# A change to a kernel

A Trainium2 kernel in raw Bass. Each change is traced through the code before it is run; then its result is given, and at the end why.

## The inputs

From the reference program:

~~~python
kernel_name = 'mk_macaron_d4_jaxref_r8_e0c879'
~~~

The reference program's inputs, by name, type and shape:

~~~text
L0_attn_x: float32 [32, 256, 128]
L0_attn_A: float32 [64, 64]
L0_attn_Bw: float32 [64, 128]
L0_attn_Bb: float32 [64]
L0_attn_Cw: float32 [128, 64]
L0_attn_Cb: float32 [128]
L0_attn_Dw: float32 [128, 128]
L0_attn_Db: float32 [128]
L0_attn_W_ih: float32 [384, 128]
L0_attn_b_ih: float32 [384]
L0_attn_W_hh: float32 [384, 128]
L0_attn_b_hh: float32 [384]
L0_attn_proj_w: float32 [128, 128]
L0_attn_proj_b: float32 [128]
L0_attn_gate_w: float32 [2, 128]
L0_attn_gate_b: float32 [2]
L0_ffn_W1: float32 [128, 512]
L0_ffn_b1: float32 [512]
L0_ffn_quantum_phases: float32 [512]
L0_ffn_quantum_weights_real: float32 [512]
L0_ffn_quantum_weights_imag: float32 [512]
L0_ffn_W2: float32 [512, 128]
L0_ffn_b2: float32 [128]
L1_attn_Wq: float32 [128, 128]
L1_attn_Wk: float32 [128, 128]
L1_attn_Wv: float32 [128, 256]
L1_attn_Wg: float32 [128, 256]
L1_attn_Wgk: float32 [128, 4]
L1_attn_bgk: float32 [4]
L1_attn_Wo: float32 [256, 128]
L1_attn_gnorm_w: float32 [64]
L1_ffn_gate_w: float32 [128, 8]
L1_ffn_gate_b: float32 [8]
L1_ffn_W1: float32 [8, 128, 512]
L1_ffn_b1: float32 [8, 512]
L1_ffn_W2: float32 [8, 512, 128]
L1_ffn_b2: float32 [8, 128]
L2_attn_in_proj_w: float32 [384, 128]
L2_attn_in_proj_b: float32 [384]
L2_attn_out_w: float32 [128, 128]
L2_attn_out_b: float32 [128]
L2_ffn_gate_w: float32 [16, 128]
L2_ffn_w_gate: float32 [16, 128, 64]
L2_ffn_w_up: float32 [16, 128, 64]
L2_ffn_w_down: float32 [16, 64, 128]
L2_ffn_ws_gate: float32 [128, 128]
L2_ffn_ws_up: float32 [128, 128]
L2_ffn_ws_down: float32 [128, 128]
L3_attn_Wq: float32 [128, 128]
L3_attn_bq: float32 [128]
L3_attn_Wk: float32 [128, 128]
L3_attn_bk: float32 [128]
L3_attn_Wv: float32 [128, 128]
L3_attn_bv: float32 [128]
L3_attn_Wg: float32 [128, 128]
L3_attn_bg: float32 [128]
L3_attn_Wo: float32 [128, 128]
L3_attn_bo: float32 [128]
L3_attn_gamma: float32 [128]
L3_attn_beta: float32 [128]
L3_ffn_moe_router: float32 [128, 8]
L3_ffn_moe_w13: float32 [8, 128, 512]
L3_ffn_moe_w2: float32 [8, 256, 128]
~~~

## The kernel

This version passes the check below. Parts that the changes do not touch are left out, as marked.

~~~python
import math
from contextlib import ExitStack, contextmanager
import numpy as np
import concourse.bass as bass
from concourse import mybir
ALU = mybir.AluOpType
ACT = mybir.ActivationFunctionType
F32 = mybir.dt.float32
BF16 = mybir.dt.bfloat16
I32 = mybir.dt.int32
F32R = mybir.dt.float32r
AX_X = mybir.AxisListType.X
P = 128
D = 128
TILE = 512
SEQ = 256
EPS = 1e-5
LOWEST = -3.0e38
def super_steps(eng, steps, body):
    body(0, True, False)
    with eng.Fori(1, steps - 1) as s:
        body(s, False, False)
    body(steps - 1, False, True)
def each_step(eng, steps, body):
    for s in range(steps):
        body(s, s == 0, s == steps - 1)
class Moe:
    def __init__(self, experts, groups, group, up, softmax_all, gate, gate_w, gate_b=None, up_w=None, down_w=None,
                 bias=None, bias_down=None, sel=None, rev=None, at=None, margin_after=1,
                 at_update=1, lead=None, buffers=4,
                 deep=False):
        self.experts, self.groups, self.group, self.up, self.softmax_all = experts, groups, group, up, softmax_all
        self.gate, self.gate_w, self.gate_b, self.up_w, self.down_w = gate, gate_w, gate_b, up_w, down_w
        self.bias, self.bias_down, self.sel, self.rev = bias, bias_down, sel, rev
# ... lines 35 to 40 stand in the diff
def inverse_root(dv, v, y, a, step, T, done):
    def chain(ins, k):
        ins.then_inc(step, 1)
        yield
        dv.wait_ge(step, T * INVERSE_ROOT_STEPS + k + 2)
# ... lines 46 to 48 left out
        yield from chain(dv.scalar_tensor_tensor(out=a, in0=a, scalar=-0.5, in1=v, op0=ALU.mult, op1=ALU.mult), 3 * n + 2)
# ... lines 50 to 53 left out
INVERSE_ROOT_STEPS = 10
class Norm:
    def __init__(self, sb, ones, ident, ps, sg, N):
        self.ones, self.ident, self.ps, self.sg = ones, ident, ps[:, 0:N], sg
        self.blocks, self.rows = max(1, N // P), min(N, P)
        self.xc, self.sq = sb("xc", [P, N]), sb("sq", [P, N])
        self.v, self.y, self.a = (sb(n, [self.rows, self.blocks]) for n in ("var", "root", "root_a"))
    def mean(self, pe, cols):
        pe.matmul(self.ps, self.ones[:, :], cols, start=True, stop=True).then_inc(self.sg["mean_ready"], 1)
    def centre(self, dv, T, cols):
        dv.wait_ge(self.sg["mean_ready"], T + 1)
        dv.tensor_tensor(self.xc[:, :], cols, self.ps, ALU.subtract).then_inc(self.sg["centred"], 1)
    def centre_view(self, dv, T, cols, view):
        dv.wait_ge(self.sg["mean_ready"], T + 1)
        dv.tensor_tensor(view(self.xc), cols, view(self.ps), ALU.subtract).then_inc(self.sg["centred"], 1)
# ... lines 69 to 71 left out
    def var(self, pe, T):
        pe.wait_ge(self.sg["squared"], T + 1)
        for b in range(self.blocks):
            mm = pe.matmul(self.ps[0:self.rows, b:b + 1], self.sq[:, b * P:b * P + self.rows], self.ones[:, 0:1],
                           start=True, stop=True)
        mm.then_inc(self.sg["var_ready"], 1)
    def root(self, dv, T):
        dv.wait_ge(self.sg["var_ready"], T + 1)
        dv.tensor_scalar(self.v[:, :], self.ps[0:self.rows, 0:self.blocks], EPS, None, ALU.add)\
            .then_inc(self.sg["root_step"], 1)
        yield
        dv.wait_ge(self.sg["root_step"], T * INVERSE_ROOT_STEPS + 1)
        yield from inverse_root(dv, self.v[:, :], self.y[:, :], self.a[:, :], self.sg["root_step"], T, self.sg["root_ready"])
    def root_at_once(self, dv, T):
        for _ in self.root(dv, T):
            pass
    def spread(self, pe, T):
        pe.wait_ge(self.sg["root_ready"], T + 1)
        for b in range(self.blocks):
            mm = pe.matmul(self.ps[:, b * P:b * P + self.rows], self.y[:, b:b + 1].broadcast_to((self.rows, P)),
                           self.ident[0:self.rows, 0:self.rows], start=True, stop=True)
# ... lines 93 to 99 left out
class WideNorm:
    def __init__(self, sb, ones, ps, sg, N):
        self.ones, self.ps, self.sg = ones, ps[:, 0:N], sg
        self.xc, self.sq, self.std, self.inv = sb("xc", [P, N]), sb("sq", [P, N]), sb("std", [P, N]), sb("inv", [P, N])
    def mean(self, pe, cols):
        pe.matmul(self.ps, self.ones[:, :], cols, start=True, stop=True).then_inc(self.sg["mean_ready"], 1)
    def centre(self, dv, T, cols):
        dv.wait_ge(self.sg["mean_ready"], T + 1)
        dv.tensor_tensor(self.xc[:, :], cols, self.ps, ALU.subtract).then_inc(self.sg["centred"], 1)
# ... lines 109 to 111 left out
    def var(self, pe, T):
        pe.wait_ge(self.sg["squared"], T + 1)
        pe.matmul(self.ps, self.ones[:, :], self.sq[:, :], start=True, stop=True).then_inc(self.sg["var_ready"], 1)
    def root(self, ac, T):
        ac.wait_ge(self.sg["var_ready"], T + 1)
        ac.activation(self.std[:, :], self.ps, ACT.Sqrt, bias=self.ones.eps[:, :]).then_inc(self.sg["std_ready"], 1)
# ... lines 118 to 156 left out
HALF = 8
# ... lines 158 to 175 left out
class Rows:
    def __init__(self, sb, moved, disp, ybuf, rev, start_row, tables, tri16):
        self.moved, self.disp, self.ybuf = moved, disp, ybuf
        self.rev, self.start_row, self.tables, self.tri16 = rev, start_row, tables, tri16
# ... lines 180 to 193 left out
        at = 8 * i + 4 * j + c
# ... lines 195 to 204 left out
        at = j * GC + 4 * i + c
# ... lines 206 to 216 left out
def advance_all(steps):
    for _ in steps:
        pass
class Choice:
    def __init__(self, sb, sg, banks, psum, moe, rows, x, g, sq, scratch):
        self.sg, self.moe, self.rows, self.x, self.g, self.E = sg, moe, rows, x, g, moe.E
# ... lines 223 to 237 left out
        at = 2 * (i % 2) * TILE
        return self.psum[:, at:at + 2 * TILE].rearrange("p (b w) -> p b w", b=2)[:, :, 0:2 * (P + self.E)]\
            .rearrange("p b (c w) -> p b c w", c=2)
    def turn(self, pe):
        sg, m = self.sg, self.mask
# ... lines 243 to 250 left out
        tri, one = self.rows.tri16[:, 0:P], self.rows.tri16[:, P:2 * P]
# ... lines 252 to 260 left out
        sg = self.sg
# ... lines 262 to 273 left out
    def choose(self, dv):
        sg, g, E = self.sg, self.g, self.E
# ... lines 276 to 279 left out
        steps = [0]
        def chain(ins):
            steps[0] += 1
            ins.then_inc(sg["step"], 1)
            dv.wait_ge(sg["step"], steps[0])
        def wide(t):
# ... lines 286 to 308 left out
        if self.moe.gate_b is not None:
            chain(dv.tensor_tensor(lg2[:, :, :], self.raw[:, :, :], wide(y), ALU.mult))
            chain(dv.tensor_tensor(lg[:, :, :], lg2[:, :, :], self.moe.gate_b[:, 0:1, :].broadcast_to((P, GC, E)), ALU.add))
        else:
            chain(dv.tensor_tensor(lg[:, :, :], self.raw[:, :, :], wide(y), ALU.mult))
        chain(dv.tensor_reduce(m1[:, :, :], lg[:, :, :], AX_X, ALU.max))
        chain(dv.tensor_tensor(mk[:, :, :], lg[:, :, :], wide(m1), ALU.is_equal))
        chain(dv.tensor_tensor(c1[:, :, :], mk[:, :, :], rev, ALU.mult))
        chain(dv.tensor_reduce(cm[:, :, :], c1[:, :, :], AX_X, ALU.max))
        chain(dv.tensor_tensor(f1[:, :, :], c1[:, :, :], wide(cm), ALU.is_equal))
        chain(dv.scalar_tensor_tensor(out=lg2[:, :, :], in0=f1[:, :, :], scalar=LOWEST, in1=lg[:, :, :],
                                      op0=ALU.mult, op1=ALU.add))
        chain(dv.tensor_reduce(m2[:, :, :], lg2[:, :, :], AX_X, ALU.max))
        dv.tensor_tensor(self.dm[:, :, :], m2[:, :, :], m1[:, :, :], ALU.subtract).then_inc(sg["margin_ready"], 1)
        chain(dv.tensor_tensor(mk[:, :, :], lg2[:, :, :], wide(m2), ALU.is_equal))
        chain(dv.tensor_tensor(c1[:, :, :], mk[:, :, :], rev, ALU.mult))
        chain(dv.tensor_reduce(cm[:, :, :], c1[:, :, :], AX_X, ALU.max))
        chain(dv.tensor_tensor(f2[:, :, :], c1[:, :, :], wide(cm), ALU.is_equal))
# ... lines 327 to 351 left out
        chain(dv.scalar_tensor_tensor(out=rowf[:, :, :], in0=sk[:, :, :], scalar=-float(BLOCK),
                                      in1=start[:, g, :].rearrange("p (k a) -> p k a", a=1), op0=ALU.mult, op1=ALU.add))
        chain(dv.scalar_tensor_tensor(out=rowf[:, :, :], in0=ek[:, :, :], scalar=float(CAP), in1=rowf[:, :, :],
                                      op0=ALU.mult, op1=ALU.add))
# ... lines 356 to 358 left out
def choice_pass(nc, x, banks, psum, moe, rows, sg, tag):
    with ExitStack() as ctx:
# ... lines 361 to 363 left out
        room, at = sb("choice", [P, 7 * GC * moe.E]), [0]
# ... lines 365 to 367 left out
        choice = Choice(sb, sg, banks, psum, moe, rows, x, 0, sq, scratch)
# ... lines 369 to 378 left out
def combine_pass(nc, x, ident, banks, rows, sg, tag, pool_work=None, out=None, stored=None):
    with ExitStack() as ctx:
# ... lines 381 to 396 left out
        def _(dv):
            def update(i):
                dv.wait_ge(sg["corr_turned"], i + 1)
                cols = x[:, (HALF + i) * TILE:(HALF + i + 1) * TILE]
                dv.tensor_tensor(cols, cols, ct_ps[i % 2][:, :], ALU.add).then_inc(sg["x_updated"], 1)
# ... lines 402 to 422 left out
        if out is not None:
            @block.sync
            def _(sp):
                sp.dma_start(out[:, 0:HALF * TILE], x[:, 0:HALF * TILE]).then_inc(stored, 16)
                for i in range(HALF):
                    cols = slice((HALF + i) * TILE, (HALF + i + 1) * TILE)
                    sp.wait_ge(sg["x_updated"], i + 1)
                    sp.dma_start(out[:, cols], x[:, cols]).then_inc(stored, 16)
                sp.wait_ge(stored, 16 * (HALF + 1))
def expert_pass(nc, x, ident, banks, psum, moe, rows, sg, tag):
# ... lines 433 to 443 left out
    with ExitStack() as ctx:
# ... lines 445 to 457 left out
        choice = Choice(sb, sg, banks, psum, moe, rows, x[:, HALF * TILE:2 * HALF * TILE], 1,
# ... lines 459 to 579 left out
        def _(dv):
# ... lines 581 to 624 left out
            choice.choose(dv)
# ... lines 626 to 702 left out
def moe_pass(nc, x, ones, ident, ident16, banks, moe, sg, NT, tag, pool_work=None):
# ... lines 704 to 709 left out
    deep = moe.deep
    ahead = 2 if deep else 1
    steps = 14 + (5 if not moe.softmax_all else 9)
    NB = moe.buffers
    logits_ps = gt_ps[:, 0:4 * E].rearrange("p (b e) -> p b e", b=4)
    at_mean, at_var, at_spread, at_logits, at_turn = moe.at
    first_unit = [moe.group.index(g) for g in range(moe.groups)]
    last_unit = [max(u for u in range(U) if moe.group[u] == g) for g in range(moe.groups)]
    def broadcasts_after(u):
        return [(first_unit[g] < moe.lead[g], g) for g in range(moe.groups) if (first_unit[g] - moe.lead[g]) % U == u]
    with ExitStack() as ctx:
# ... lines 721 to 726 left out
        norm = Norm(sb, ones, ident, banks[0], sg, TILE)
# ... lines 728 to 747 left out
        def _(pe):
# ... lines 749 to 803 left out
            def body(s, first, last):
                for p in range(2):
# ... lines 806 to 808 left out
                    norm_more = not last if deep else more
                    if first and p == 0:
# ... lines 811 to 815 left out
                        if deep:
# ... lines 817 to 822 left out
                        for g in range(moe.groups):
                            if first_unit[g] < moe.lead[g]:
                                broadcast(T, g, p, False)
                    for u in range(U):
                        if more and deep and u == at_logits:
                            logits(T + 1)
                        if norm_more and u == at_mean:
                            if deep:
                                pe.wait_ge(sg["gating_step"], (T + 1) * steps + 1)
                            norm.mean(pe, tile(t + ahead))
                        if norm_more and u == at_var:
                            norm.var(pe, T + ahead)
                        if norm_more and u == at_spread:
                            norm.spread(pe, T + ahead)
                        if more and not deep and u == at_logits:
                            logits(T + 1)
                        if more and u == at_turn:
                            turn(T + 1, T + ahead + 1 if deep and norm_more else None)
# ... lines 841 to 850 left out
            super_steps(pe, NT // 2, body)
        @block.scalar
        def _(ac):
# ... lines 854 to 884 left out
            def body(s, first, last):
                for p in range(2):
                    T = 2 * s + p
                    more = not (last and p == 1)
                    norm_more = not last if deep else more
                    if first and p == 0:
# ... lines 891 to 894 left out
                        if deep:
# ... lines 896 to 898 left out
                    for u in range(U):
                        if more and u == at_logits + moe.margin_after:
                            margin(T + 1)
                        if u + 1 < U:
                            silu(T, u + 1, p, first)
# ... lines 904 to 912 stand in the diff
            super_steps(ac, NT // 2, body)
        @block.gpsimd
        def _(pool):
            work = pool_work(pool) if pool_work else iter(())
            def columns_low(T, p):
# ... lines 918 to 925 left out
            def body(s, first, last):
                for p in range(2):
                    T = 2 * s + p
                    more = not (last and p == 1)
                    norm_more = not last if deep else more
                    if first and p == 0:
                        columns_low(T, p)
                        if deep:
                            columns_low(1, 1)
# ... lines 935 to 941 stand in the diff
        @block.vector
        def _(dv):
            if rows > W3:
                dv.memset(parts[:, :, :], 0.0).then_inc(sg["parts_cleared"], 1)
                dv.wait_ge(sg["parts_cleared"], 1)
            def chain(ins, T, k):
                ins.then_inc(sg["gating_step"], 1)
                yield
                dv.wait_ge(sg["gating_step"], T * steps + k + 1)
            def choose(T):
# ... lines 952 to 1003 left out
            def advance(small, count):
                for _ in range(count):
                    next(small, None)
            def hidden(T, u, p, root, root_count, choice, choice_count):
                n, g = p * U + u, moe.group[u]
                dv.wait_ge(sg["silu_ready"], T * U + u + 1)
                if moe.up:
                    dv.wait_ge(sg["up_ready"], T * U + u + 1)
                    if g is None:
                        dv.tensor_tensor(hid[n % NB][:, :], hid[n % NB][:, :], u_ps[n % 2][:, :], ALU.mult)\
                            .then_inc(sg["hidden_ready"], 1)
                        advance(root, root_count)
                        advance(choice, choice_count)
# ... lines 1017 to 1019 left out
                    advance(root, root_count)
                    advance(choice, choice_count)
# ... lines 1022 to 1025 left out
                advance(root, root_count)
                advance(choice, choice_count)
# ... lines 1028 to 1031 left out
            def update(T, cols):
                dv.wait_ge(sg["down_done"], (T + 1) * U)
                dv.scalar_tensor_tensor(out=cols, in0=y_ps[:, :], scalar=0.5, in1=cols,
                                        op0=ALU.mult, op1=ALU.add).then_inc(sg["x_updated"], 1)
            def per_slot(count, start, end):
                slots = (end - start) * (2 if moe.up else 1)
                return -(-count // slots)
            def body(s, first, last):
                for p in range(2):
# ... lines 1041 to 1043 left out
                    norm_more = not last if deep else more
                    if first and p == 0:
                        norm.centre(dv, T, tile(0))
                        for _ in norm.root(dv, T):
                            pass
                        normalise(T, False)
                        for _ in choose(T):
                            pass
                        if deep:
                            norm.centre(dv, 1, tile(1))
                            for _ in norm.root(dv, 1):
                                pass
# ... lines 1056 to 1075 stand in the diff
            super_steps(dv, NT // 2, body)
TURNS = float(np.float32(0.1 / (2 * np.pi)))
ROUND = 1.5 * 2.0 ** 23
TWO_PI = 6.283184
FFN_SIGNALS = ["h_ready", "phase_ready", "rounded", "fraction_ready", "sine_ready", "mixed", "relu_ready",
               "down_done", "y_read", "x_updated"]
def quantum_constants(nc, w, wide, tag):
    with ExitStack() as ctx:
# ... lines 1084 to 1087 left out
        sg = ctx.enter_context(Signals(nc, tag, ["step", "reduced", "waves"]))
# ... lines 1089 to 1092 left out
        def _(dv):
# ... lines 1094 to 1105 left out
            chain(dv.scalar_tensor_tensor(out=wide["turns"][:, :], in0=b1[:, :], scalar=TURNS, in1=ta[:, :],
# ... lines 1107 to 1118 left out
            chain(dv.tensor_scalar(wide["factor"][:, :], k[:, :], 0.1, None, ALU.mult))
            dv.tensor_scalar(wide["half_b2"][:, :], w["b2"][:, :], 0.5, None, ALU.mult)
# ... lines 1121 to 1125 left out
def ffn_pass(nc, x, ones, ident, banks, w, wide, sg, NT, tag, meanwhile=None, pool_work=None):
    U, HB = 4, 4
    h_ps, v_ps, y_ps = [banks[b] for b in (1, 2, 3, 4)], [banks[5], banks[6]], banks[7]
    with ExitStack() as ctx:
# ... lines 1130 to 1132 left out
        norm = Norm(sb, ones, ident, banks[0], sg, TILE)
# ... lines 1134 to 1137 left out
        if meanwhile:
            block.sync(meanwhile)
        if pool_work:
            @block.gpsimd
            def _(pool):
                advance_all(pool_work(pool))
        def tile(t):
            return x[:, bass.ds(t * TILE, TILE)]
        class Unit:
            def __init__(self, T, p, u, first):
                self.T, self.p, self.u, self.n = T, p, u, p * U + u
                self.past = p * U + u if first else 2 * U
                self.count = T * U + u + 1
# ... lines 1151 to 1157 left out
        def _(pe):
            def up(i):
                if i.u == 0:
                    pe.wait_ge(sg["xn_ready"], i.T + 1)
                if i.past >= HB:
                    pe.wait_ge(sg["mixed"], i.count - HB)
                pe.matmul(h_ps[i.n % HB][:, :], w["w1"][:, i.u, :], xn[i.p][:, :], start=True, stop=True)\
                    .then_inc(sg["h_ready"], 1)
            def down(i):
                if i.u == 0 and i.past >= U:
                    pe.wait_ge(sg["y_read"], i.T)
                pe.wait_ge(sg["relu_ready"], i.count)
                pe.matmul(y_ps[:, :], w["w2"][:, i.u, :], hid[i.n % 2][:, :], start=(i.u == 0), stop=(i.u == U - 1))\
                    .then_inc(sg["down_done"], 1)
            def body(s, first, last):
                for p in range(2):
# ... lines 1174 to 1183 left out
                    for u in range(U):
                        ahead = unit(s, p, u + 3, first, last)
                        if ahead:
                            up(ahead)
# ... lines 1188 to 1195 left out
            super_steps(pe, NT // 2, body)
        @block.scalar
        def _(ac):
            def phase(i):
                ac.wait_ge(sg["h_ready"], i.count)
                if i.past >= 2:
                    ac.wait_ge(sg["fraction_ready"], i.count - 2)
                ac.activation(v_ps[i.n % 2][:, :], h_ps[i.n % HB][:, :], ACT.Identity, scale=TURNS,
                              bias=wide["turns"][:, i.u:i.u + 1]).then_inc(sg["phase_ready"], 1)
            def wave(i):
                ac.wait_ge(sg["fraction_ready"], i.count)
                ac.activation(sine[i.n % 2][:, :], frac[i.n % 2][:, :], ACT.Sin, scale=-TWO_PI)\
                    .then_inc(sg["sine_ready"], 1)
            def relu(i):
                ac.wait_ge(sg["mixed"], i.count)
                if i.past >= 2:
                    ac.wait_ge(sg["down_done"], i.count - 2)
                ac.activation(hid[i.n % 2][:, :], mixed[i.n % 2][:, :], ACT.Relu, bias=w["b1"][:, i.u:i.u + 1])\
                    .then_inc(sg["relu_ready"], 1)
            def halve(T, past):
# ... lines 1216 to 1218 left out
                ac.activation(y_sb[:, :], y_ps[:, :], ACT.Identity, scale=0.5, bias=wide["half_b2"][:, 0:1])\
# ... lines 1220 to 1242 left out
            super_steps(ac, NT // 2, body)
        @block.vector
        def _(dv):
            def fraction(i):
                dv.wait_ge(sg["phase_ready"], i.count)
                dv.tensor_scalar(rnd[i.n % 2][:, :], v_ps[i.n % 2][:, :], ROUND, None, ALU.add)\
                    .then_inc(sg["rounded"], 1)
                dv.wait_ge(sg["rounded"], i.count)
                if i.past >= 2:
                    dv.wait_ge(sg["sine_ready"], i.count - 2)
# ... lines 1253 to 1255 left out
            def mix(i):
                dv.wait_ge(sg["sine_ready"], i.count)
                if i.past >= 2:
                    dv.wait_ge(sg["relu_ready"], i.count - 2)
                dv.scalar_tensor_tensor(out=mixed[i.n % 2][:, :], in0=sine[i.n % 2][:, :],
                                        scalar=wide["factor"][:, i.u:i.u + 1], in1=h_ps[i.n % HB][:, :],
# ... lines 1262 to 1265 left out
            def body(s, first, last):
                for p in range(2):
# ... lines 1268 to 1276 left out
                    root = iter(()) if last else norm.root(dv, T + 2)
                    for u in range(U):
# ... lines 1279 to 1281 left out
                        if u >= 1:
                            for _ in range(2):
                                next(root, None)
                        if next_one:
                            mix(next_one)
                        if u >= 1:
                            for _ in range(2):
                                next(root, None)
# ... lines 1290 to 1294 left out
                        norm.normalise(dv, T + 2, [(xn[p][:, :], whole)])
                if last:
                    update(T)
            super_steps(dv, NT // 2, body)
A3_SIGNALS = ["cleared", "q_ready", "k_ready", "g_ready", "v_ready", "q_kept", "k_kept", "g_kept", "v_kept", "r_cleared",
# ... lines 1300 to 1306 stand in the diff
        def sb(name, shape, dt=F32):
            return ctx.enter_context(nc.sbuf_tensor(f"{tag}_{name}", shape, dt))
        xn = [sb(f"xn{i}", [P, TILE]) for i in range(2)]
        norm = Norm(sb, ones, ident, banks[0], sg, TILE)
        norm2 = Norm(lambda n, sh: sb(n + "2", sh), ones, ident, banks[2], sg2, TILE)
# ... lines 1312 to 1318 left out
        pair_ps = [banks[5], banks[6]]
# ... lines 1320 to 1332 left out
        def _(pe):
# ... lines 1334 to 1342 left out
            def pairs(T, c, n, before):
                out = pair_ps[n % 2]
# ... lines 1345 to 1352 left out
                elif c < LEVELS:
# ... lines 1354 to 1358 left out
                else:
                    pe.wait_ge(sg["factored"], T * 8 + c)
                    for b in range(SEQS):
                        mm = pe.matmul(out[:, b * P:(b + 1) * P], kt[c % 2][:, b * SEQ:b * SEQ + P],
# ... lines 1363 to 1383 left out
            def body(s, first, last):
                for p in range(2):
                    T = 2 * s + p
                    fresh, more = first and p == 0, not (last and p == 1)
                    if fresh:
                        norm.mean(pe, tile(0))
                        norm.var(pe, 0)
                        norm.spread(pe, 0)
# ... lines 1392 to 1397 stand in the diff
                            mean2(T - 1)
                        if not fresh and c == 5:
                            norm2.var(pe, T - 1)
                        if not fresh and c == 6:
                            norm2.spread(pe, T - 1)
# ... lines 1403 to 1414 left out
            super_steps(pe, NT // 2, body)
        @block.scalar
        def _(ac):
            def keep(T, before):
# ... lines 1419 to 1423 left out
                ac.activation(PR[:, :], banks[3][:, :], ACT.Sigmoid, bias=w["bg"][:, 0:1]).then_inc(sg["g_kept"], 1)
# ... lines 1425 to 1441 left out
            super_steps(ac, NT // 2, body)
        @block.gpsimd
        def _(pool):
            work = pool_work(pool) if pool_work else iter(())
# ... lines 1446 to 1448 left out
            def body(s, first, last):
                for p in range(2):
                    T = 2 * s + p
                    pool.wait_ge(sg["r_cleared"], T + 1)
                    pool.wait_ge(sg["g_kept"], T + 1)
                    for m in range(LEVELS - 1):
                        pool.wait_ge(sg["factored"], T * 8 + m + 1)
                        pool.tensor_tensor(half(R, m, 0), half(R, m, 0), half_end(PR, m, 1), ALU.mult)\
                            .then_inc(sg["p_started"], 1)
# ... lines 1458 to 1464 stand in the diff
        @block.vector
        def _(dv):
            dv.wait_ge(ready, 1)
            def clear_r(T, before):
# ... lines 1469 to 1475 left out
            def factor(T, m, before):
                c = m + 1
                if m == 0:
                    dv.wait_ge(sg["q_kept"], T + 1)
                    dv.wait_ge(sg["k_kept"], T + 1)
                    dv.wait_ge(sg["g_kept"], T + 1)
# ... lines 1482 to 1489 left out
            def place(T, c, n):
                dv.wait_ge(sg["pairs_ready"], T * 9 + c + 1)
                src = pair_ps[n % 2]
                if c == 0 and not (isinstance(T, int) and T == 0):
                    dv.wait_ge(sg["o_ready"], T)
                elif 0 < c < LEVELS:
                    dv.wait_ge(sg["placed"], T * 9 + c)
                if c < LEVELS:
# ... lines 1498 to 1500 left out
                elif c < LEVELS:
# ... lines 1502 to 1513 left out
            def finish(T):
                norm2.normalise(dv, T, [(zn[:, :], whole)])
                dv.wait_ge(sg2["xn_ready"], T + 1)
# ... lines 1517 to 1520 left out
            def body(s, first, last):
                for p in range(2):
# ... lines 1523 to 1531 left out
                    for c in range(9):
                        if 1 <= c < LEVELS:
# ... lines 1534 to 1554 left out
            super_steps(dv, NT // 2, body)
A1_SIGNALS = ["q_ready", "k_ready", "logit_ready", "g_ready", "v_ready", "q_kept", "k_kept", "v_kept", "g_kept",
# ... lines 1557 to 1559 left out
def head_gla_pass(nc, x, ones, ident, banks, w, sg, NT, tag, pool_work=None):
    BLK, H, DK, DV = TILE // P, 4, 32, 64
    PAIRS = 4
    WIDE = SEQ + P
    with ExitStack() as ctx:
# ... lines 1565 to 1567 left out
        norm = Norm(sb, ones, ident, banks[0], sg, TILE)
# ... lines 1569 to 1584 left out
        def _(pe):
# ... lines 1586 to 1608 left out
            def spread(T, j):
# ... lines 1610 to 1614 left out
                for c in range(2):
                    b, h = j // 2, 2 * (j % 2) + c
                    out = banks[1 + j % 2][:, c * SEQ:(c + 1) * SEQ]
                    pe.matmul(out, gk[:, 2 * b, h:h + 1].broadcast_to((P, P)), w["tri"][:, :],
                              start=True, stop=False)
                    mm = pe.matmul(out[:, P:SEQ], gk[:, 2 * b + 1, h:h + 1].broadcast_to((P, P)),
                                   w["tri"][:, 0:P], start=False, stop=True)
                mm.then_inc(sg["exponent_spread"], 1)
            def scores(T, j, c):
                b, h, n = j // 2, 2 * (j % 2) + c, 2 * j + c
                rows = slice(DK * h, DK * h + DK)
                if n < 2:
                    pe.wait_ge(sg["g_kept"], 2 * T + n + 1)
                else:
                    pe.wait_ge(sg["pairs_ready"], T * 8 + n - 1)
                at = b * SEQ
                out = banks[3 + n % 2]
                pe.matmul(out[:, 0:SEQ], k[rows, at:at + P], q[rows, at:at + SEQ], start=True, stop=True)
                pe.matmul(out[:, SEQ:WIDE], k[rows, at + P:at + SEQ], q[rows, at + P:at + SEQ],
                          start=True, stop=True).then_inc(sg["qk_ready"], 1)
            def values(T, j, c):
# ... lines 1636 to 1639 left out
                out = banks[5 + j % 2][DV * c:DV * (c + 1), b * SEQ:(b + 1) * SEQ]
                cut = slice(DV * h, DV * (h + 1))
                pe.matmul(out, v[:, 2 * b, cut], pairs[n % 2][:, 0:SEQ], start=True, stop=False)
                pe.matmul(out[:, P:SEQ], v[:, 2 * b + 1, cut], pairs[n % 2][:, SEQ:WIDE], start=False, stop=True)\
# ... lines 1644 to 1693 left out
            super_steps(pe, NT // 2, body)
        @block.scalar
        def _(ac):
# ... lines 1697 to 1708 left out
            def keep_g_v(T, p):
                for c in range(2):
                    ac.wait_ge(sg["g_ready"], 2 * T + c + 1)
                    ac.activation(silu[p][c][:, :], banks[3 + c][:, :], ACT.Silu).then_inc(sg["g_kept"], 1)
# ... lines 1713 to 1717 left out
            def root_mean(T, c):
                ac.wait_ge(sg["ms_ready"], 2 * T + c + 1)
                ac.activation(lms[:, :], banks[7][:, :], ACT.Ln, bias=ones.eps[:, :]).then_inc(sg["log_ms"], 1)
# ... lines 1721 to 1755 left out
            super_steps(ac, NT // 2, body)
        @block.gpsimd
        def _(pool):
            work = pool_work(pool) if pool_work else iter(())
            def mask(T, j):
                pool.wait_ge(sg["exp_ready"], T * PAIRS + j + 1)
                for at in (0, SEQ):
# ... lines 1763 to 1765 left out
            def body(s, first, last):
                for p in range(2):
                    for j in range(PAIRS):
                        mask(2 * s + p, j)
                        next(work, None)
                        next(work, None)
            (each_step if pool_work else super_steps)(pool, NT // 2, body)
            advance_all(work)
        @block.vector
        def _(dv):
# ... lines 1776 to 1792 left out
            def exponent(T, j, before):
# ... lines 1794 to 1796 left out
                for c in range(2):
                    b, h = j // 2, 2 * (j % 2) + c
                    src = banks[1 + j % 2][:, c * SEQ:(c + 1) * SEQ]
                    dv.tensor_scalar(dec[j % 2][:, c, 0:SEQ], src, cum[:, 2 * b, h:h + 1], 0.0,
                                     ALU.subtract, ALU.min)
                    ins = dv.tensor_scalar(dec[j % 2][:, c, SEQ:WIDE], src[:, P:SEQ], cum[:, 2 * b + 1, h:h + 1],
# ... lines 1803 to 1857 left out
            super_steps(dv, NT // 2, body)
# ... lines 1859 to 1861 left out
def window_attention_pass(nc, x, ones, ident, banks, w, twice_bo, sg, NT, tag):
    WIN, SHIFT, H = 64, 32, 8
    PAIRS, WINDOWS = TILE // (2 * WIN), TILE // WIN
    KEPT = SEQ - SHIFT
    with ExitStack() as ctx:
# ... lines 1867 to 1869 left out
        norm = WideNorm(sb, ones, banks[0], sg, TILE)
# ... lines 1871 to 1878 left out
        def tile(t):
            return x[:, bass.ds(t * TILE, TILE)].rearrange("p (b n) -> p b n", n=SEQ)
        def by_seq(tensor):
            return tensor[:, :].rearrange("p (b n) -> p b n", n=SEQ)
        def rolled(out):
            return [(by_seq(out)[:, :, 0:KEPT], lambda v: by_seq(v)[:, :, SHIFT:SEQ]),
                    (by_seq(out)[:, :, KEPT:SEQ], lambda v: by_seq(v)[:, :, 0:SHIFT])]
        @block.tensor
        def _(pe):
# ... lines 1888 to 1912 left out
            def turn(T, j):
# ... lines 1914 to 1918 left out
                for c in range(H // 2):
                    mm = pe.transpose(banks[3 + j % 2][:, c * P:(c + 1) * P],
                                      prob[j % 2][:, 2 * c:2 * c + 2, :].rearrange("p h n -> p (h n)"), ident[:, :])
# ... lines 1922 to 1960 left out
            super_steps(pe, NT // 2, body)
        @block.scalar
        def _(ac):
# ... lines 1964 to 1987 left out
            def body(s, first, last):
                for p in range(2):
                    T = 2 * s + p
                    fresh, more = first and p == 0, not (last and p == 1)
                    if fresh:
                        norm.square(ac, 0)
                        norm.root(ac, 0)
# ... lines 1995 to 1998 left out
                    for j in range(PAIRS):
# ... lines 2000 to 2003 left out
                        if j == 3 and more:
                            norm.root(ac, T + 1)
# ... lines 2006 to 2009 left out
            super_steps(ac, NT // 2, body)
        @block.gpsimd
        def _(pool):
# ... lines 2013 to 2024 left out
            super_steps(pool, NT // 2, body)
        @block.vector
        def _(dv):
# ... lines 2028 to 2057 left out
            def update(T):
                dv.wait_ge(sg["y_kept"], T + 1)
                kept, wrapped = tile(T)[:, :, SHIFT:SEQ], tile(T)[:, :, 0:SHIFT]
                dv.tensor_tensor(kept, kept, by_seq(y)[:, :, 0:KEPT], ALU.add)
                dv.tensor_tensor(wrapped, wrapped, by_seq(y)[:, :, KEPT:SEQ], ALU.add).then_inc(sg["x_updated"], 1)
# ... lines 2063 to 2082 left out
                        norm.normalise(dv, T + 1, rolled(xs[1 - p]))
                if last:
                    update(T)
            super_steps(dv, NT // 2, body)
A0_SIGNALS = ["r_in", "hn_in", "z_in", "s_in", "r_out", "z_out", "sg_out", "rh_done", "n_in", "n_out", "keep_done",
# ... lines 2088 to 2094 stand in the diff
    with ExitStack() as ctx:
        def sb(name, shape, dt=F32):
            return ctx.enter_context(nc.sbuf_tensor(f"{tag}_{name}", shape, dt))
        xn = [sb(f"xn{i}", [P, N]) for i in range(2)]
        norm = Norm(sb, ones, ident, banks[7], sg, N)
        i_n = [sb(f"in{i}", [P, N]) for i in range(2)]
        hist = [sb(f"hist{i}", [P, STEPS, B]) for i in range(2)]
        shist = [sb(f"shist{i}", [S, STEPS, B]) for i in range(2)]
        r, z, n_, rh, npre, keep, minus = ([sb(f"{n}{i}", [P, B]) for i in range(2)] for n in
                                           ("r", "z", "n", "rh", "npre", "keep", "minus"))
        sgm = [sb(f"sgm{i}", [S, B]) for i in range(2)]
# ... lines 2106 to 2108 left out
        if meanwhile:
            block.sync(meanwhile)
        by_seq = x[:, :].rearrange("p (b n) -> p b n", n=SEQ)
# ... lines 2112 to 2120 left out
        def _(pe):
# ... lines 2122 to 2134 left out
            def step(c, t, p):
                at = c * STEPS + t
                cols = slice(t * B, (t + 1) * B)
                h = before_step(p, t, hist)
                pe.wait_ge(sg["h_ready"], at + 1)
                pe.matmul(banks[p][:, cols], w["w_hh"][:, 0, :], h, start=False, stop=True,
                          skip_group_check=True).then_inc(sg["r_in"], 1)
                pe.matmul(banks[6][:, (t % 2) * B:(t % 2 + 1) * B], w["w_hh"][:, 2, :], h, start=True, stop=True)\
                    .then_inc(sg["hn_in"], 1)
                pe.matmul(banks[2 + p][:, cols], w["w_hh"][:, 1, :], h, start=False, stop=True,
                          skip_group_check=True).then_inc(sg["z_in"], 1)
                pe.wait_ge(sg["s_ready"], at + 1)
                pe.matmul(banks[4 + p][0:S, cols], w["a"][:, :], before_step(p, t, shist), start=False, stop=True,
# ... lines 2148 to 2168 left out
            def body(s, first, last):
                for p in range(2):
# ... lines 2171 to 2180 left out
                    for t in range(STEPS):
# ... lines 2182 to 2202 left out
                            norm.spread(pe, c + 1)
                        if more and t == 13:
                            project_in(c + 1, 1 - p)
                        if more and t == 14:
                            project_r(1 - p)
# ... lines 2208 to 2213 stand in the diff
                    state_out(c, 1)
                    input_out(1)
                    hidden_out(c, 1)
            super_steps(pe, CH // 2, body)
        @block.scalar
        def _(ac):
# ... lines 2220 to 2223 left out
            def step(c, t, p):
                at = c * STEPS + t
                cols = slice(t * B, (t + 1) * B)
                ac.wait_ge(sg["r_in"], at + 1)
                ac.activation(r[t % 2][:, :], banks[p][:, cols], ACT.Sigmoid, bias=wide["b_r"][:, 0:1])\
                    .then_inc(sg["r_out"], 1)
                ac.wait_ge(sg["z_in"], at + 1)
                ac.activation(z[t % 2][:, :], banks[2 + p][:, cols], ACT.Sigmoid, bias=wide["b_z"][:, 0:1])\
# ... lines 2232 to 2235 left out
                ac.activation(sgm[t % 2][:, :], banks[4 + p][0:S, cols], ACT.Sigmoid, bias=w["bb"][:, 0:1])\
# ... lines 2237 to 2290 left out
        def _(dv):
            dv.memset(shist[1][:, STEPS - 1, :], 0.0).then_inc(sg["s_ready"], 1)
            dv.memset(hist[1][:, STEPS - 1, :], 0.0).then_inc(sg["h_ready"], 1)
            def step(c, t, p):
                at = c * STEPS + t
                cols = slice(t * B, (t + 1) * B)
                dv.wait_ge(sg["r_out"], at + 1)
                dv.wait_ge(sg["hn_in"], at + 1)
                dv.scalar_tensor_tensor(out=rh[t % 2][:, :], in0=banks[6][:, (t % 2) * B:(t % 2 + 1) * B],
# ... lines 2300 to 2304 left out
                dv.tensor_tensor(npre[t % 2][:, :], rh[t % 2][:, :], i_n[p][:, cols], ALU.add).then_inc(sg["n_in"], 1)
# ... lines 2306 to 2314 left out
                dv.scalar_tensor_tensor(out=shist[p][:, t, :], in0=banks[4 + p][0:S, cols],
                                        scalar=w["bb"][:, 0:1], in1=sgm[t % 2][:, :], op0=ALU.add, op1=ALU.mult)\
                    .then_inc(sg["s_ready"], 1)
            def take(c, kind):
# ... lines 2319 to 2321 left out
                out, bias = ((fa, wide["b_ssm"]), (fb, w["proj_b"]))[kind]
                dv.scalar_tensor_tensor(out=out[:, :], in0=banks[7][:, 0:N], scalar=bias[:, 0:1],
                                        in1=gates[kind][:, :], op0=ALU.add, op1=ALU.mult).then_inc(sg["y_taken"], 1)
            def body(s, first, last):
                for p in range(2):
# ... lines 2327 to 2332 left out
                    for t in range(STEPS):
# ... lines 2334 to 2338 left out
                        if more and t == 9:
                            root = norm.root(dv, c + 1)
                        if more and t in (9, 10, 11):
                            for _ in range(4):
                                next(root, None)
# ... lines 2344 to 2364 left out
def constants():
# ... lines 2366 to 2386 left out
    c["a1_tri"] = np.concatenate([tri, np.ones((P, P), np.float32)], 1)
# ... lines 2388 to 2404 left out
def program(nc, a, shapes, out):
    T_ALL = a["x"].shape[1]
    NT = T_ALL // TILE
    ctx = ExitStack()
    with ctx:
        def sb(name, shape, dt=F32):
            return ctx.enter_context(nc.sbuf_tensor(name, shape, dt))
        psum = ctx.enter_context(nc.psum_tensor("bank", [P, 8 * TILE], F32))
        banks = [psum[:, i * TILE:(i + 1) * TILE] for i in range(8)]
        x = sb("x_sb", [P, T_ALL])
# ... lines 2415 to 2425 left out
        ones, ident = Ones(kept["c_ones"], eps), kept["c_ident"]
# ... lines 2427 to 2435 left out
        tri16 = sb("tri16", [P, 2 * P], BF16)
# ... lines 2437 to 2440 left out
        wide0 = {n: sb(n, [P, 1]) for n in ("b_r", "b_z", "b_ssm")}
        wide = {"turns": sb("turns", [P, 4]), "factor": sb("factor", [P, 4]), "half_b2": sb("half_b2", [P, 1])}
# ... lines 2443 to 2457 left out
        with ExitStack() as here:
# ... lines 2459 to 2469 left out
            def _(dv):
# ... lines 2471 to 2473 left out
                dv.tensor_copy(ident16[:, :], ident[:, :])
# ... lines 2475 to 2481 left out
        def keep_first(sp):
# ... lines 2483 to 2493 left out
        def prepare():
            for name in routed_weights["l3"]:
                high_of[name] = start.enter_context(nc.sbuf_tensor(name + "_high", list(shapes[name]), F32R))
            with nc.Block() as block:
                @block.vector
                def _(dv):
                    dv.wait_ge(loaded, 16 * (1 + len(loads)))
                    for n, at in (("b_r", 0), ("b_z", 1)):
                        dv.tensor_tensor(wide0[n][:, :], kept["a0_b_ih"][:, at:at + 1], kept["a0_b_hh"][:, at:at + 1],
                                         ALU.add)
                    dv.tensor_tensor(wide0["b_ssm"][:, :], kept["a0_cb"][:, :], kept["a0_db"][:, :], ALU.add)
                    dv.tensor_scalar(twice_bo[:, :], kept["a2_bo"][:, :], 2.0, None, ALU.mult)
                    dv.tensor_copy(tri16[:, :], kept["a1_tri"][:, :])
# ... lines 2507 to 2534 left out
        quantum_constants(nc, ffn_w, wide, "qc")
        def weights_of(prefix):
            return {n[3:]: kept[n] for n in kept if n[:3] == prefix + "_"}
        def first_ffn(tag):
            with Signals(nc, tag, NORM_SIGNALS + FFN_SIGNALS) as sg:
                ffn_pass(nc, x, ones, ident, banks, ffn_w, wide, sg, NT, tag, clear_rows)
        def ffn(tag, cols, pool_work):
            with Signals(nc, tag, NORM_SIGNALS + FFN_SIGNALS) as sg:
# ... lines 2543 to 2549 stand in the diff
        def window_attention(tag):
            with Signals(nc, tag, WIDE_NORM_SIGNALS + A2_SIGNALS) as sg:
# ... lines 2552 to 2562 stand in the diff
            halves = [x[:, h * HALF * TILE:(h + 1) * HALF * TILE] for h in range(2)]
            run(tag + "a", halves[0], rows.gather_rest if before else None)
            if before:
                with Signals(nc, tag + "c", ["first_weighted", "combined", "corr_turned", "x_updated"]) as sg:
                    combine_pass(nc, x, ident, banks, rows, sg, tag + "c")
# ... lines 2568 to 2572 left out
        def experts(tag, layer):
            with Signals(nc, tag, CHOICE_SIGNALS + EXPERT_SIGNALS) as sg:
                expert_pass(nc, x, ident, banks, psum, layer, rows, sg, tag)
# ... lines 2576 to 2583 left out
        rows = Rows(sb, moved, disp, ybuf, kept["c_rev8"], kept["c_start_row"],
                    [kept["c_" + n] for n in ("threshold", "upto", "number", "start")], tri16)
# ... lines 2586 to 2604 left out
        with Signals(nc, "p8", ["first_weighted", "combined", "corr_turned", "x_updated"]) as sg:
            combine_pass(nc, x, ident, banks, rows, sg, "p8", rows.gather_rest, out, stored)
def lay_out(i):
# ... lines 2608 to 2634 left out
    def padded(v, rows, cols):
        return np.pad(v, ((0, rows - v.shape[0]), (0, cols - v.shape[1])))
# ... lines 2637 to 2684 left out
~~~

## The check

Each version is built for the chip and then run in the instruction-level simulator with its race detector on. The run must end, and the outputs must be finite and agree with the reference within bounds. A version can fail by a data race, a semaphore race, a deadlock, NaN or inf, wrong values, a read of memory that it has not written, or a refusal by the build. The simulator fills memory that was never written with NaN and refuses most reads of bytes that still belong to an earlier tile.

## Change 1, to the kernel above

~~~diff
--- before.py
+++ after.py
@@ -35,6 +35,9 @@
         self.at, self.margin_after, self.at_update, self.lead, self.buffers = at, margin_after, at_update, lead, buffers
         self.deep = deep
         self.units, self.weighted = len(group), sum(g is not None for g in group)
+def keep_clock(pe, out, tri16, count):
+    for _ in range(count):
+        pe.matmul(out, tri16[:, 0:P], tri16[:, :], start=True, stop=True)
 NORM_SIGNALS = ["mean_ready", "centred", "squared", "var_ready", "root_step", "root_ready", "spread_ready",
                 "xn_ready"]
 GUESS = 1597463007.0
@@ -904,9 +907,9 @@
                         elif more:
                             silu(T + 1, 0, 1 - p, first)
                         high_part(T, u, p, first)
-                        if norm_more and u == at_mean:
+                        if norm_more and u == at_mean + 1:
                             norm.square(ac, T + ahead)
-                        if norm_more and u == at_spread:
+                        if norm_more and u == at_spread + 1:
                             columns_high(T + ahead, p if deep else 1 - p)
                         if more and u == at_turn:
                             keep(T + 1, 1 - p)
@@ -935,7 +938,7 @@
                     for u in range(U):
                         low_part(T, u, p)
                         next(work, None)
-                        if norm_more and u == at_spread:
+                        if norm_more and u == at_spread + 1:
                             columns_low(T + ahead, p if deep else 1 - p)
             (each_step if pool_work else super_steps)(pool, NT // 2, body)
             advance_all(work)
@@ -1056,20 +1059,20 @@
                             normalise(1, True)
                     root, root_count, choice, choice_count = iter(()), 0, iter(()), 0
                     for u in range(U):
-                        if norm_more and u == at_var + 1:
-                            root, root_count = norm.root(dv, T + ahead), per_slot(INVERSE_ROOT_STEPS + 1, u, at_spread)
-                        if more and u == at_logits + 1:
-                            choice, choice_count = choose(T + 1), per_slot(steps + 4, u, at_turn)
+                        if norm_more and u == at_var + 2:
+                            root, root_count = norm.root(dv, T + ahead), per_slot(INVERSE_ROOT_STEPS + 1, u, at_spread + 1)
+                        if more and u == at_logits + 2:
+                            choice, choice_count = choose(T + 1), per_slot(steps + 4, u, at_turn + 1)
                         hidden(T, u, p, root, root_count, choice, choice_count)
-                        if u == at_spread - 1:
+                        if u == at_spread:
                             advance(root, INVERSE_ROOT_STEPS + 1)
-                        if u == at_turn - 1:
+                        if u == at_turn:
                             advance(choice, steps + 4)
                         if u == moe.at_update and not (first and p == 0):
                             update(T - 1, tile(t - 1))
-                        if norm_more and u == at_mean:
+                        if norm_more and u == at_mean + 1:
                             norm.centre(dv, T + ahead, tile(t + ahead))
-                        if norm_more and u == at_spread:
+                        if norm_more and u == at_spread + 1:
                             normalise(T + ahead, True)
                     if last and p == 1:
                         update(T, tile(t))
@@ -1300,7 +1303,7 @@
               "p_started", "factored", "products", "pairs_ready", "placed", "o_ready", "o_kept", "y_ready", "y_kept",
               "scaled", "x_updated"]
 LEVELS = 8
-def channel_gla_pass(nc, x, ones, ident, banks, w, sg, sg2, NT, tag, pool_work=None):
+def channel_gla_pass(nc, x, ones, ident, banks, w, tri16, sg, sg2, NT, tag, pool_work=None):
     BLK = TILE // P
     SEQS = TILE // SEQ
     with ExitStack() as ctx:
@@ -1392,6 +1395,8 @@
                     project(T, p)
                     for c in range(9):
                         pairs(T, c, 9 * p + c, not (fresh and c < 2))
+                        if 1 <= c < LEVELS:
+                            keep_clock(pe, pair_ps[(9 * p + c) % 2][:, 2 * P:4 * P], tri16, 10 if c == 6 else 4)
                         if not fresh and c == 1:
                             output(T - 1)
                         if not fresh and c == 3:
@@ -1458,7 +1463,7 @@
                         pool.wait_ge(sg["p_started"], T * 7 + m + 1)
                         pool.tensor_tensor(half(PR, m, 1), half(PR, m, 1), half_end(PR, m, 0), ALU.mult)\
                             .then_inc(sg["products"], 1)
-                        next(work, None)
+                    for _ in range(10):
                         next(work, None)
             (each_step if pool_work else super_steps)(pool, NT // 2, body)
             advance_all(work)
@@ -2088,7 +2093,7 @@
               "minus_done", "h_ready", "s_ready", "projected", "in_ready", "in_kept", "gate_ready",
               "gate_kept", "y_ready", "y_taken", "summed", "x_updated", "cleared"]
 STEPS = 16
-def recurrent_pass(nc, x, ones, ident, banks, w, wide, sg, B, tag, meanwhile=None):
+def recurrent_pass(nc, x, ones, ident, banks, w, wide, tri16, sg, B, tag, meanwhile=None):
     CH = SEQ // STEPS
     N = STEPS * B
     S = w["a"].shape[0]
@@ -2208,6 +2213,8 @@
                             project_z(1 - p)
                         if more and t == 15:
                             project_s(1 - p)
+                        if not (not fresh and t in (0, 2, 4, 5, 6)) and not (more and t in (7, 12, 13, 14, 15)):
+                            keep_clock(pe, banks[6][:, 2 * P:4 * P], tri16, 5 if more and t == 9 else 9)
                 if last:
                     gate(c, 1, 0)
                     gate(c, 1, 1)
@@ -2543,7 +2550,7 @@
                 ffn_pass(nc, cols, ones, ident, banks, ffn_w, wide, sg, NT // 2, tag, None, pool_work)
         def recurrent(tag):
             with Signals(nc, tag, NORM_SIGNALS + A0_SIGNALS) as sg:
-                recurrent_pass(nc, x, ones, ident, banks, weights_of("a0"), wide0, sg, T_ALL // SEQ, tag, keep_first)
+                recurrent_pass(nc, x, ones, ident, banks, weights_of("a0"), wide0, tri16, sg, T_ALL // SEQ, tag, keep_first)
         def head_gla(tag, cols, pool_work):
             with Signals(nc, tag, NORM_SIGNALS + A1_SIGNALS) as sg:
                 head_gla_pass(nc, cols, ones, ident, banks, weights_of("a1"), sg, NT // 2, tag, pool_work)
@@ -2552,11 +2559,11 @@
                 window_attention_pass(nc, x, ones, ident, banks, weights_of("a2"), twice_bo, sg, NT, tag)
         def channel_gla(tag, cols, pool_work):
             with Signals(nc, tag, NORM_SIGNALS + A3_SIGNALS) as sg, Signals(nc, tag + "n", NORM_SIGNALS) as sg2:
-                channel_gla_pass(nc, cols, ones, ident, banks, weights_of("a3"), sg, sg2, NT // 2, tag, pool_work)
+                channel_gla_pass(nc, cols, ones, ident, banks, weights_of("a3"), tri16, sg, sg2, NT // 2, tag, pool_work)
         def paired_experts(tag, cols, pool_work):
             layer = Moe(16, 8, list(range(8)) + [None], True, True, kept["m2_gate"], cut["m2_wg"],
                         up_w=cut["m2_wu"], down_w=cut["m2_wd"], sel=sel16, rev=kept["c_rev16"],
-                        at=(1, 3, 6, 0, 7), margin_after=3, at_update=0, lead=[2] + [3] * 7, buffers=6, deep=True)
+                        at=(1, 3, 6, 0, 7), margin_after=4, at_update=1, lead=[2] + [3] * 7, buffers=6, deep=True)
             with Signals(nc, tag, NORM_SIGNALS + MOE_SIGNALS) as sg:
                 moe_pass(nc, cols, ones, ident, ident16, banks, layer, sg, NT // 2, tag, pool_work)
         def in_halves(tag, layer, run, before, after):
~~~

### Trace

1. The hunks, in order.
- `keep_clock`: new helper, `count` matmuls of `tri16[:, 0:P]` by `tri16[:, :]` into `out`, `start=True, stop=True`, with no wait and no increment.
- `moe_pass` ScalarE: `norm.square` and `columns_high` move one unit later.
- `moe_pass` GpSimd: `columns_low` moves one unit later.
- `moe_pass` VectorE: root, choice, centre and normalise start and finish one unit later. The TensorE places stay.
- `channel_gla_pass`: new parameter `tri16`. After `pairs` for c = 1..7, 4 (10 at c = 6) matmuls go into `pair_ps[(9 * p + c) % 2][:, 2 * P:4 * P]`, which is bank 5 or 6, columns 256..511.
- GpSimd there: two `next(work, None)` per m become ten per tile after the m loop.
- `recurrent_pass`: new parameter `tri16`. 9 (or 5) matmuls go into `banks[6][:, 2 * P:4 * P]` at the steps that its guard selects.
- Callers pass `tri16`. `paired_experts` changes `margin_after` 3 to 4 and `at_update` 0 to 1.

2. Operands of `keep_clock`. `tri16` is `[P, 2 * P]` BF16, so the stationary operand is 128x128, the moving operand is 128x256 and the output is 128x256 fp32, or 1 KiB inside a 2 KiB bank. Both inputs are in SBUF and the output is in PSUM, which is legal for TensorE. No space is added. This closes.

3. Who writes `tri16` before `recurrent_pass` reads it? `dv.tensor_copy(tri16[:, :], kept["a1_tri"][:, :])` stands in `prepare`, in the same VectorE body that writes `wide0["b_r"]`. The recurrent pass already reads `bias=wide["b_r"][:, 0:1]` from that `wide0`. The call of `prepare` is left out, but the recurrent pass needs this body to have run, and the copy is part of it. `tri16` comes from the program-level `sb`, so it is not freed between passes. This closes.

4. Accumulation bits in bank 6. A junk matmul with `start=True` clears the bits of the whole bank on all four quadrants. Could a group be open there? The printed writer of bank 6 is `banks[6][:, (t % 2) * B:(t % 2 + 1) * B], w["w_hh"][:, 2, :], h, start=True, stop=True`, a group of one matmul. The printed open groups (`start=False`) are in `banks[p]`, `banks[2 + p]` and `banks[4 + p]`. The data bytes also stay apart: N = 16 * B is a tile within one bank, so B is at most 32 and the hidden columns lie below 64. No wrong sum comes from this.

5. Timing in bank 6. Is the VectorE read of bank 6 ordered with the junk writes? At step t TensorE waits `h_ready` at + 1, then issues the r matmul, the bank 6 matmul (`hn_in`), the z matmul and, after `s_ready`, the state matmul. The left-out body lines may add more work; the guard leaves out t in (0, 2, 4, 5, 6) when not `fresh` and t in (7, 12, 13, 14, 15) with `more`. `keep_clock` then starts with no wait. VectorE waits `r_out` >= at + 1 and `hn_in` >= at + 1, then reads `in0=banks[6][:, (t % 2) * B:(t % 2 + 1) * B]`.

First trip, c = 0, t = 0, at = 0: `fresh` makes the first exclusion false and t is not in (7, 12..15), so nine matmuls are issued. VectorE's read needs only r_out = 1 (ScalarE's sigmoid) and hn_in = 1. Both become possible before the junk matmuls, and nothing makes the junk wait for the read. A middle trip, t = 8, behaves the same with nine. At t = 9 with `more` there are five.

Is the next step's order of any help? `h_ready` for t + 1 holds the next real bank 6 matmul behind the read, but the junk stands before that wait in program order. The two accesses are therefore unordered in one bank, and they share partitions 0..127.

6. Do disjoint columns excuse it? The Trainium skill's page on PSUM says that a TensorE write and a VectorE read in one bank and quadrant collide even at disjoint columns, that the hardware does not arbitrate, and that PSUM is to be guarded by bank and quadrant. So the 256-column offset does not close the question. It is a bank conflict.

7. The same question in `channel_gla_pass`. `pairs(T, c, 9 * p + c, ...)` writes `pair_ps[n % 2]` and raises `pairs_ready`; the next TensorE instructions are `keep_clock` into that same bank. VectorE's `place` does `dv.wait_ge(sg["pairs_ready"], T * 9 + c + 1)` and takes `src = pair_ps[n % 2]`. For T = 0, p = 0, c = 1: n = 1, bank 6; VectorE is released at pairs_ready = 2 while four junk matmuls of 256 columns follow at once. At c = 6 ten follow in bank 5. At c = 7 of p = 1, n = 16, again bank 5. No wait separates them. This is the same conflict, more direct than in step 5. Whether `pairs` itself uses columns 256..511 for c < 8 is in left-out lines and is not decided here.

8. GpSimd work in the channel pass. Fourteen `next` per tile become ten, and `advance_all(work)` drains the remainder. No item is lost. This closes.

9. MoE schedule with at = (1, 3, 6, 0, 7), U = 9. `per_slot(steps + 4, 2, 8)` has 12 slots; steps = 23, so 27 / 12 rounds up to 3. Choice ends by u = 7 at the latest (`advance(choice, steps + 4)`), and root by u = 6. ScalarE's margin at u = 4 needs choice steps that VectorE takes at u = 2 and 3. This closes.

10. One wait in TensorE is tighter: at u = 1, `pe.wait_ge(sg["gating_step"], (T + 1) * steps + 1)`. That count comes from the first choice step of tile T + 1, which VectorE now takes inside `hidden(T, 2, ...)`, after `silu_ready` T * 9 + 3 and `up_ready` T * 9 + 3. Has TensorE issued unit 2 before its slot u = 1? If units are issued one ahead, it has not, and the engines would block in a cycle; if two ahead, it has. Those lines (841 to 850) are left out, so this stays open.

11. Weighing. The bank conflicts of steps 5 and 7 rest on printed lines, with no wait between `keep_clock` and VectorE's read of the same bank. The possible cycle of step 10 rests on unseen lines and concerns only the expert pass. The forecast is a race on a PSUM bank, first met in bank 6 of the recurrent pass or in banks 5 and 6 of the channel pass. The remaining doubt is whether the detector judges by bank or by byte.

Verdict before the run: it fails with a data race (chance of passing: 33 in 100).

### Result

The version failed with a data race.

~~~text
PsumBankConflict: PSUM bank conflict (core 0): DVE READ(bank) and the earlier PE WRITE(bank) both use PSUM bank 6, partitions 0-31, and nothing orders them: the earlier instruction is PE instruction #300 and engine DVE is only synchronized with PE instructions through #289.
Prior Instruction I-1339 :  PE Matmult out=[dt.float32@bank_set+3328:[[4096, 128], [1, 256]]] in=[dt.bfloat16@tri16_set:[[256, 128], [1, 256]], dt.bfloat16@tri16_set:[[256, 128], [1, 128]]] start_tensor_calc=True stop_tensor_calc=True tile_size=(128, 128) tile_position=(0, 0) 
Current Instruction I-3829 : DVE TensorScalarPtr wait:S[p1_hn_in]>=1 out=[dt.float32@p1_rh0_set:[[32, 128], [1, 32]]] in=[dt.float32@bank_set+3072:[[4096, 128], [1, 32]], dt.float32@k_others_set+6908:[[7274, 128], [1, 1]], dt.float32@p1_r0_set:[[32, 128], [1, 32]]] op0=AluOpType.add reverse0=False op1=AluOpType.mult reverse1=False apply_transpose=False is_tensor_scalar_addr=False is_scalar_tensor_tensor=True is_tensor_tensor_scan=False negate_second_output=False  update:S[p1_rh_done]++1
~~~

## Trying a fix

Steps 5 and 7 found this. PE #300, the prior write, is the last of nine junk matmuls at bank 6, columns 256 to 511 (`bank_set+3328`). The DVE read at `+3072` waits only `p1_hn_in` >= 1, hence #289. This repair waits for `rh_done` before that junk, and for `placed` before the channel junk.

~~~diff
--- before.py
+++ after.py
@@ -1395,7 +1395,9 @@
                     project(T, p)
                     for c in range(9):
+                        if 1 <= c < LEVELS:
+                            if not (fresh and c < 2):
+                                pe.wait_ge(sg["placed"], T * 9 + c - 1)
+                            keep_clock(pe, pair_ps[(9 * p + c) % 2][:, 2 * P:4 * P], tri16, 10 if c == 6 else 4)
                         pairs(T, c, 9 * p + c, not (fresh and c < 2))
-                        if 1 <= c < LEVELS:
-                            keep_clock(pe, pair_ps[(9 * p + c) % 2][:, 2 * P:4 * P], tri16, 10 if c == 6 else 4)
                         if not fresh and c == 1:
                             output(T - 1)
@@ -2215,4 +2217,5 @@
                             project_s(1 - p)
                         if not (not fresh and t in (0, 2, 4, 5, 6)) and not (more and t in (7, 12, 13, 14, 15)):
+                            pe.wait_ge(sg["rh_done"], c * STEPS + t + 1)
                             keep_clock(pe, banks[6][:, 2 * P:4 * P], tri16, 5 if more and t == 9 else 9)
                 if last:
~~~

`rh_done` puts the bank 6 junk after the read of step t, and `hn_in` of the next step puts the next read after the junk. In the channel pass the junk follows the placement from two pairs earlier and precedes `pairs_ready` of its own pair. Both waits should add no cycle, since TensorE likely waits for the same events next. The `gating_step` wait of step 10 stays open: a deadlock in the expert pass may show. Chance of passing: 66 in 100.

The patched version passed the check.

The pass confirms both waits together; neither was run alone, and no chip ran the patched version. The patch cures the fault. It gives up junk matmuls beside the `rh_done` instruction, and channel junk directly after its own pair. "waits only `p1_hn_in` >= 1" is false of VectorE: it first waits `r_out` >= at + 1. In `step` TensorE's next printed wait is for `h_ready`, not for `rh_done`; the new wait there closes no cycle because TensorE issues the r and `hn_in` matmuls, which release `rh_done`, before it. For the channel pass, that TensorE waits for the same event next and that `placed` rises after the bank's last read rest on left-out lines.

## Why change 1 failed

The deciding rule is in the PSUM page of the Trainium skill: a TensorE write and a VectorE read conflict by bank and quadrant, even at disjoint columns. In the passing kernel the next bank 6 matmul of `step` came after a wait on `h_ready`, and no junk stood before it.

A chip would be harmed too where the accesses overlap in time: the page gives status 1004 and wrong read data.

The trace in hindsight. Step 5 decided it, with step 6 supplying the rule; both hold.

The result settles step 11's doubt: the check judges by bank, since the two accesses share no column. Step 7's second conflict was not reached in the failing run; the patched version orders the junk there behind `placed`. Step 10's open cycle is settled by the pass, because the expert schedule is unchanged in the patched version and that run ends.

Step 3 inferred the unprinted call of `prepare`. Step 9's margin claim rests on the left-out body of `choose`, and step 7 on the unprinted increment of `pairs_ready`.

To carry over. When filler matmuls are added to keep TensorE busy, look for every VectorE or ScalarE read or write of the same PSUM bank and quadrant that nothing orders with the filler; unused columns give no protection. Put the filler behind a wait that covers the last such access, or choose a bank for which a wait already passed by TensorE covers it. The next such access must in turn be ordered after the filler, for example by a wait for the filler or for a matmul issued after it.
